# A change to a kernel

A Trainium2 kernel in raw Bass. Each change is traced through the code before it is run; then its result is given, and at the end why.

## The inputs

From the reference program:

~~~python
kernel_name = 'mk_cond_seq_d4_seqx_r8_0c1cfa'
~~~

The reference program's inputs, by name, type and shape:

~~~text
x: float32 [2, 512, 128]
cond_1024: float32 [2, 128]
fside_1x1xSxS_0: float32 [1, 1, 512, 512]
L0_cond_norm_g: float32 [128]
L0_cond_norm_b: float32 [128]
L0_cond_Wq: float32 [128, 128]
L0_cond_bq: float32 [128]
L0_cond_Wk: float32 [128, 128]
L0_cond_bk: float32 [128]
L0_cond_Wv: float32 [128, 128]
L0_cond_bv: float32 [128]
L0_cond_emb_W: float32 [128, 256]
L0_cond_emb_b: float32 [256]
L0_cond_sn_g: float32 [128]
L0_cond_sn_b: float32 [128]
L0_cond_out_W: float32 [128, 128]
L0_cond_out_b: float32 [128]
L1_cond_ada_w: float32 [128, 768]
L1_cond_ada_b: float32 [768]
L1_cond_ssm_w1: float32 [128, 128]
L1_cond_ssm_b1: float32 [128]
L1_cond_ssm_w2: float32 [128, 128]
L1_cond_ssm_b2: float32 [128]
L1_cond_ff_w1: float32 [128, 256]
L1_cond_ff_b1: float32 [256]
L1_cond_ff_w2: float32 [256, 128]
L1_cond_ff_b2: float32 [128]
L2_cond_norm1_g: float32 [128]
L2_cond_norm1_b: float32 [128]
L2_cond_Wq: float32 [128, 128]
L2_cond_Wk: float32 [128, 128]
L2_cond_Wv: float32 [128, 128]
L2_cond_Wo: float32 [128, 128]
L2_cond_norm2_g: float32 [128]
L2_cond_norm2_b: float32 [128]
L2_cond_W1: float32 [128, 512]
L2_cond_W2: float32 [512, 128]
L2_cond_ada_W: float32 [128, 768]
L2_cond_ada_b: float32 [768]
L3_cond_qkv_w: float32 [384, 128]
L3_cond_q_bias: float32 [128]
L3_cond_v_bias: float32 [128]
L3_cond_scale_mul: float32 [1, 16, 1, 1]
L3_cond_proj_w: float32 [128, 128]
L3_cond_proj_b: float32 [128]
L3_cond_fc1_w: float32 [512, 128]
L3_cond_fc1_b: float32 [512]
L3_cond_fc2_w: float32 [128, 512]
L3_cond_fc2_b: float32 [128]
L3_cond_ada_w: float32 [768, 128]
L3_cond_ada_b: float32 [768]
~~~

## The kernel

This version passes the check below. Parts that the changes do not touch are left out, as marked.

~~~python
from contextlib import ExitStack
import numpy as np
import concourse.bass as bass
from concourse import mybir
ALU = mybir.AluOpType
ACT = mybir.ActivationFunctionType
AX = mybir.AxisListType
F32 = mybir.dt.float32
F32R = mybir.dt.float32r
P = 128
B, T, H, DH = 2, 512, 16, 8
TT = T // P
HG = 4
NG = B * H // HG
NE = NG * HG * TT
GB = H // HG
SP = 32
# ... lines 18 to 23 stand in the diff
LAG = 24
LN_EPS = [1e-5, 1e-5, 1e-6, 1e-6, 1e-5, 1e-5, 1e-6, 1e-6]
NLN = len(LN_EPS)
LN_STATE = [0, None, 1, 2, 3, 4, 5, 6]
NMOD = 20
NUP = 7
NO_BIAS = (3, 4)
W_LOADS = [
    [("ones", 128), ("cond", 2), ("scales", 16), ("vec", 100), ("mod0", 256), ("ident", 128), ("blocks", 128), ("l0_q", 128),
     ("l0_k", 128), ("l0_v", 128), ("l0_bq", 128), ("l0_bv", 128), ("l0_o", 128)],
# ... lines 34 to 40 left out
for _name, _n in [("modb", NMOD), ("g", 2 * NLN), ("b", 2 * NLN), ("outb", 2 * NUP), ("eps", NLN), ("bk", 1),
                  ("l1_a", 1), ("l1_c", 2), ("l2_a", 0), ("l3_a", 4), ("l3_bq", 1), ("scale", 1)]:
# ... lines 43 to 45 left out
MLPS = [
    (2, 1, "l1_a", "l1_b", "l1_a", ACT.Gelu, 1),
    (3, 2, "l1_c", "l1_d", "l1_c", ACT.Gelu_apprx_tanh, 2),
# ... lines 49 to 55 stand in the diff
            return ctx.enter_context(nc.sbuf_tensor(name, shape, dt))
        def sem(name):
            return ctx.enter_context(nc.semaphore(name))
        wt, load_of = {}, {}
        tiles = []
        for n, cols in enumerate(W_LOADS):
            tile = sb(f"weights{n}", [P, sum(c for _, c in cols)])
# ... lines 63 to 69 left out
        ones, ident, blocks, sumsel = wt["ones"], wt["ident"], wt["blocks"], wt["sumsel"]
        state = [sb(f"state{k}", [P, B, T]) for k in range(2)]
        state_b = sb("state_b", [P, B, T])
        xc = sb("xc", [P, B, T])
        sq = sb("sq", [P, B, T])
        lnv = sb("lnv", [P, B, T])
        rstd = sb("rstd", [P, B, T])
        xn = sb("xn", [P, B, T])
        xm = sb("xm", [P, B, T])
        hid = sb("hid", [P, 4, B, T])
        silc = sb("silc", [P, 2])
# ... lines 81 to 87 left out
        qs = sb("qs", [P, B, T])
        qd = hid[:, 0]
        qe = hid[:, 1]
        qp = hid[:, 2]
        qmx = sb("qmx", [P, B, TT * H])
        qsum = sb("qsum", [P, B, TT * H])
        kmx = sb("kmx", [P, B, 4])
# ... lines 95 to 100 left out
        qh = [hid[:, t].bitcast(F32R) for t in range(2)]
        ql = [hid[:, 2 + t].bitcast(F32R) for t in range(2)]
        vx = sb("vx", [P, NG, TT, HG, SP])
        qg = [sb(f"qg{u}", [P, T], F32R) for u in range(RING)]
        kg = [sb(f"kg{u}", [P, HG, T], F32R) for u in range(RING)]
        diag = sb("diag", [P, T])
        mx = [sb(f"mx{u}", [P, TT * HG]) for u in range(2)]
        nmx = [sb(f"nmx{u}", [P, TT, 2, HG], F32R) for u in range(2)]
        mrow = [sb(f"mrow{u}", [HG * 2, T], F32R) for u in range(2)]
        prob = [sb(f"prob{n}", [P, 2, T]) for n in range(NPROB // 2)]
        osb = [sb(f"osb{u}", [P, T]) for u in range(2)]
        inv = [sb(f"inv{u}", [P, TT * HG]) for u in range(2)]
        onorm = hid[:, :, :, :].rearrange("p a b t -> p (a b) t")
        junk = [sb(f"junk{n}", [P, T]) for n in range(2)]
        ctxm = junk[0][:, 0:B * P].rearrange("p (b n) -> p b n", b=B)
# ... lines 116 to 130 stand in the diff
        ld_bq, ld_bk = sem("ld_bias_q"), sem("ld_bias_k")
        s_silc, s_modmm, s_mod, s_modok = sem("silu_cond"), sem("mod_products"), sem("mod_steps"), sem("mods_ready")
# ... lines 133 to 136 left out
        s_q0, s_k0, s_v0 = sem("l0_q"), sem("l0_k"), sem("l0_v")
        s_qstep, s_qd, s_qe, s_qp = sem("l0_q_steps"), sem("l0_q_shifted"), sem("l0_q_exp"), sem("l0_q_probs")
        s_kstep, s_kb, s_ke = sem("l0_k_steps"), sem("l0_k_shift"), sem("l0_k_exp")
# ... lines 140 to 142 left out
        s_rows = sem("rows_written")
        s_ones, s_qmul = sem("ones_rows"), sem("scale_clipped")
        att = []
        for a in range(3):
            att.append({n: sem(f"{n}{a}") for n in (
# ... lines 148 to 150 left out
            if a == 1:
                att[a]["b_score"] = sem("b_score1")
# ... lines 153 to 159 stand in the diff
                             "bias_shift_spread", "bias_k_shifted"))
        s_out = sem("out_written")
        def w(name, a=0, n=P):
            return wt[name][:, a:a + n]
# ... lines 164 to 169 left out
        def v1(name, k=0):
            return vec[:, VEC[name] + k:VEC[name] + k + 1]
# ... lines 172 to 176 left out
        def loaded(eng, name):
            eng.wait_ge(ld_w[load_of[name]], 16)
# ... lines 179 to 194 left out
        def _(sp):
            sp.dma_start(state[0][:, 0, :], xT[:, 0, :]).then_inc(ld_x[0], 16)
            sp.dma_start(tiles[0][:], loads[0]).then_inc(ld_w[0], 16)
            sp.dma_start(state[0][:, 1, :], xT[:, 1, :]).then_inc(ld_x[1], 16)
            for n in range(1, len(W_LOADS)):
                sp.dma_start(tiles[n][:], loads[n]).then_inc(ld_w[n], 16)
            sp.dma_start(bk_all[:], bias_k).then_inc(ld_bk, 16)
# ... lines 202 to 229 stand in the diff
                        for t in range(2):
# ... lines 231 to 236 stand in the diff
                    for i in range(NG):
                        if i + 2 < NG:
# ... lines 239 to 249 stand in the diff
            for b in range(B):
                x_ready(sp, NUP, b)
                sp.dma_start(out[:, b, :], state[NUP % 2][:, b, :]).then_inc(s_out, 16)
            sp.wait_ge(s_out, 16 * B)
        @block.tensor
        def _(pe):
            mm = nc.tensor.matmul
            def norm(n):
                for b in range(B):
                    if LN_STATE[n] is None:
                        pe.wait_ge(s_ysb, b + 1)
                        src = ysb
                    else:
                        x_ready(pe, LN_STATE[n], b)
                        src = state[LN_STATE[n] % 2]
                    mm(ps[:, b, :], ones, src[:, b, :], start=True, stop=True).then_inc(s_mean, 1)
                for b in range(B):
                    pe.wait_ge(s_sq, nth(n, b))
                    mm(ps[:, 2 + b, :], ones, sq[:, b, :], start=True, stop=True).then_inc(s_var, 1)
            def mlp(m):
                n, nb, w1, w2, _, _, _ = MLPS[m]
                base = mlp_base[m]
                for b in range(B):
# ... lines 273 to 282 stand in the diff
                for b in range(B):
                    for j in range(nb):
                        pe.wait_ge(s_hid, base + b * nb + j + 1)
                        last = mm(ps[:, b, :], w(w2, j * P), hid[:, j, b, :], start=(j == 0), stop=(j == nb - 1))
                    last.then_inc(s_m2, 1)
            def attention(a):
                s = att[a]
                def softmax(v):
                    s = att[v]
                    ring = 2 * BANKS if v == BOUNDED else BANKS
# ... lines 293 to 299 stand in the diff
                           start=True, stop=True).then_inc(s["a_score"], 1)
                    def turn_max(i):
# ... lines 302 to 306 left out
                        for qt in range(TT):
                            last = nc.tensor.transpose(ps[0:2 * HG, 7, qt * P:(qt + 1) * P],
                                                       nmx[i % 2][:, qt, :, :].rearrange("p t j -> p (t j)").bitcast(F32),
                                                       ident)
                        last.then_inc(s["m_turned"], 1)
                    def score(e):
# ... lines 313 to 319 stand in the diff
                            pe.wait_ge(s["b_exp"], e - ring + 1)
                        mm(ps[:, e % ring, :], kg[i % RING][:, j, kt * P:(kt + 1) * P], qg[i % RING][:],
                           start=True, stop=True).then_inc(s["b_raw"], 1)
                    def values(n):
                        i, kt = n // TT, n % TT
                        if v == BOUNDED:
                            pe.wait_ge(s["dv_biased"], 3 * (n + 1))
                            pe.wait_ge(s["gp_biased"], n + 1)
                        else:
                            pe.wait_ge(s["b_exp"], 4 * n + 4)
                        if kt == 0:
                            pe.wait_ge(att[a]["v_ready"], TT * (1 + i // GB))
                            if v == BOUNDED and i >= 2:
                                pe.wait_ge(s["o_norm"], i - 1)
                            if v != BOUNDED and i >= 1:
                                pe.wait_ge(s["o_copied"], i)
                        for j in range(HG):
                            last = mm(ps[SP * j:SP * (j + 1), out_bank(v, i), :], vx[:, i, kt, j, :], prob_of(4 * n + j),
                                      start=(kt == 0), stop=(kt == TT - 1))
                        last.then_inc(s["pv"], 1)
                    def turn_sums(i):
# ... lines 341 to 345 left out
                        for qt in range(TT):
                            last = mm(ps[:, turn_bank(v, i), qt * HG:(qt + 1) * HG], osb[i % 2][:, qt * P:(qt + 1) * P], sumsel,
                                      start=True, stop=True)
                        last.then_inc(s["o_sum"], 1)
                    def spread(i):
                        pe.wait_ge(s["o_inv"], i + 1)
                        if v != BOUNDED:
                            pe.wait_ge(s["m_row"], min(i + 3, NG))
                        for qt in range(TT):
                            for j in range(HG):
# ... lines 356 to 361 stand in the diff
                                turn_max(0)
                            a_block(n)
                    back = 13 if v == BOUNDED else ring + 3
                    for e in range(NE + back - 2):
                        i = e // 16
                        if e < NE:
                            score(e)
                        if v != BOUNDED and e + LAG < NE:
                            a_block(e + LAG)
                        if e >= back and (e - back) % 4 == 0:
# ... lines 372 to 377 stand in the diff
                            spread(i - 1)
                        if v == BOUNDED and e % 16 == 3 and 2 <= i:
# ... lines 380 to 382 left out
                    turn_sums(NG - 1)
                    spread(NG - 1)
                    for b in range(B):
                        for g in range(GB):
                            pe.wait_ge(s["o_norm"], b * GB + g + 1)
                            last = mm(ps[:, b, :], w(("l2_o", "l3_o")[a], g * P), onorm[:, b * GB + g, :],
                                      start=(g == 0), stop=(g == GB - 1))
                        last.then_inc(att[a]["proj"], 1)
                if a == 0:
                    for b in range(B):
# ... lines 393 to 399 left out
                        for t in range(TT):
                            last = mm(ps[:, b, t * P:(t + 1) * P], xm[:, b, t * P:(t + 1) * P], w("l2_v"),
                                      start=True, stop=True)
                        last.then_inc(s["v_mm"], 1)
                else:
                    for b in range(B):
                        pe.wait_ge(s_ln, nth(6, b))
                        for n, name in enumerate(("l3_q", "l3_k")):
                            mm(ps[:, 4 + 2 * b + n, :], w(name), xm[:, b, :], start=True, stop=True).then_inc(s["qkv"], 1)
                        for t in range(TT):
                            last = mm(ps[:, b, t * P:(t + 1) * P], xm[:, b, t * P:(t + 1) * P], w("l3_v"),
                                      start=True, stop=True)
# ... lines 412 to 418 stand in the diff
                    by_bound(pe, softmax)
# ... lines 420 to 431 stand in the diff
                    last = mm(ps[:, 4 + b, t * P:(t + 1) * P], xm[:, b, t * P:(t + 1) * P], w("l0_q"), start=True, stop=True)
                last.then_inc(s_q0, 1)
                for t in range(TT):
# ... lines 435 to 440 stand in the diff
                for t in range(TT):
                    last = nc.tensor.transpose(ps[:, 6 + b, t * P:(t + 1) * P], ke[:, b, t * P:(t + 1) * P], ident)
                last.then_inc(s_ktT, 1)
            for b in range(B):
                pe.wait_ge(s_ktok, b + 1)
                pe.wait_ge(s_vtok, b + 1)
                for t in range(TT):
                    last = mm(ps[:, b, 0:P], ktok[:, b, t * P:(t + 1) * P], vtok[:, b, t * P:(t + 1) * P],
                              start=(t == 0), stop=(t == TT - 1))
                last.then_inc(s_ctx, 1)
            for b in range(B):
                pe.wait_ge(s_qp, b + 1)
                for t in range(TT):
                    last = nc.tensor.transpose(ps[:, 4 + b, t * P:(t + 1) * P], qp[:, b, t * P:(t + 1) * P], ident)
                last.then_inc(s_qTp, 1)
            for b in range(B):
                pe.wait_ge(s_qT, b + 1)
                pe.wait_ge(s_ctxm, b + 1)
                mm(ps[:, 2 + b, :], ctxm[:, b, :], qT[:, b, :], start=True, stop=True).then_inc(s_y, 1)
            norm(1)
            for b in range(B):
                pe.wait_ge(s_silh, b + 1)
# ... lines 463 to 472 stand in the diff
            attention(0)
            norm(5)
            mlp(2)
            norm(6)
            loaded(pe, "l3_q")
            attention(1)
            norm(7)
            mlp(3)
# ... lines 481 to 487 stand in the diff
                    if LN_STATE[n] is None:
                        dv.wait_ge(s_ysb, b + 1)
# ... lines 490 to 497 stand in the diff
                    V.tensor_tensor(xn[:, b, :], xc[:, b, :], rstd[:, b, :], ALU.mult).then_inc(s_xnn, 1)
                    dv.wait_ge(s_xnn, nth(n, b))
                    V.tensor_scalar(xm[:, b, :], xn[:, b, :], ln_a[:, n, b:b + 1], ln_b[:, n, b:b + 1],
                                    ALU.mult, ALU.add).then_inc(s_ln, 1)
            def update(k, ready, base):
                for b in range(B):
                    dv.wait_ge(ready, base + b + 1)
                    if k in NO_BIAS:
                        x_ready(dv, k, b)
                        src = state[k % 2]
                    else:
                        dv.wait_ge(s_xb, [0, 1, 2, None, None, 3, 4][k] * 2 + b + 1)
                        src = state_b
                    V.scalar_tensor_tensor(out=state[(k + 1) % 2][:, b, :], in0=ps[:, b, :], scalar=gate[:, k, b:b + 1],
                                           in1=src[:, b, :], op0=ALU.mult, op1=ALU.add).then_inc(s_x, 1)
            def split_pair(s, b, t, src, ready, count):
                dv.wait_ge(ready, count)
                dv.wait_ge(s["hi"], 2 * b + t + 1)
                V.tensor_tensor(ql[t][:, b, :], src, qh[t][:, b, :].bitcast(F32), ALU.subtract).then_inc(s["lo"], 1)
            def attention(a):
                s = att[a]
                if a == 0:
                    for b in range(B):
                        for n, (name, dst) in enumerate((("qcos", xc), ("qsin", sq), ("cos", lnv), ("sin", rstd))):
# ... lines 522 to 542 stand in the diff
                        for t in range(TT):
                            V.tensor_tensor(vx[:, b * GB:(b + 1) * GB, t, :, 0:DH],
# ... lines 545 to 562 stand in the diff
                        i, c = n // 16, n % 16
                        dv.wait_ge(s["a_score"], n + 1)
                        dst = mx[i % 2][:, c:c + 1]
                        bank = ps[:, BANKS + n % BANKS, :]
                        if v == 0:
                            V.tensor_reduce(dst, bank, AX.X, ALU.max).then_inc(s["a_max"], 1)
# ... lines 569 to 596 left out
                    if v != BOUNDED:
# ... lines 598 to 605 left out
                        for e in range(NE - LAG, NE):
                            if v == 1:
                                add_bias(e)
# ... lines 609 to 617 stand in the diff
                    else:
                        for n in range(NE // HG):
# ... lines 620 to 624 left out
                            V.tensor_tensor(pair[:], pair[:], bk_sb[kt].unsqueeze(1).to_broadcast([P, 2, T]),
                                            ALU.mult).then_inc(s["dv_biased"], 2)
                            dv.wait_ge(s["b_exp"], 4 * n + 4)
                            V.tensor_tensor(prob_of(4 * n + 2), prob_of(4 * n + 2), bk_sb[kt],
                                            ALU.mult).then_inc(s["dv_biased"], 1)
# ... lines 630 to 633 left out
                        normalise(NG - 2)
                        invert(NG - 1)
                        normalise(NG - 1)
                if a == 0:
# ... lines 638 to 671 stand in the diff
            V.tensor_scalar(smax[:, 1:2], smax[:, 0:1], float(np.log(BOUND)), None, ALU.is_gt).then_inc(s_flag0, 1)
            dv.wait_ge(ld_w[0], 16)
            V.tensor_copy(ln_a[:, 0, :], vec[:, VEC["g"]:VEC["g"] + 2]).then_inc(s_modok, 1)
            V.tensor_copy(ln_b[:, 0, :], vec[:, VEC["b"]:VEC["b"] + 2]).then_inc(s_modok, 1)
# ... lines 676 to 681 stand in the diff
                            ALU.add).then_inc(s_mod, 1)
            dv.wait_ge(s_mod, 1)
            V.tensor_scalar(scale1[:], mods[:, 0:7, :], 1.0, None, ALU.add).then_inc(s_mod, 1)
            V.tensor_copy(gate[:, 1:NUP, :], mods[:, 14:20, :]).then_inc(s_mod, 1)
            dv.wait_ge(s_mod, 3)
            V.tensor_tensor(ln_a[:, 1:NLN, :], scale1[:],
                            vec[:, VEC["g"] + 2:VEC["g"] + 2 * NLN].rearrange("p (n b) -> p n b", b=B),
                            ALU.mult).then_inc(s_modok, 1)
            V.tensor_tensor(ln_t[:], scale1[:], vec[:, VEC["b"] + 2:VEC["b"] + 2 * NLN].rearrange("p (n b) -> p n b", b=B),
                            ALU.mult).then_inc(s_mod, 1)
            dv.wait_ge(s_modok, 3)
            V.tensor_tensor(gate_b[:], gate[:], vec[:, VEC["outb"]:VEC["outb"] + 2 * NUP].rearrange("p (n b) -> p n b", b=B),
                            ALU.mult).then_inc(s_modok, 1)
# ... lines 695 to 718 stand in the diff
                                ps[:, b, :].rearrange("p (t n) -> p t n", t=TT),
                                wt["l0_bv"].unsqueeze(1).to_broadcast([P, TT, P]), ALU.add).then_inc(s_vtok, 1)
            for b in range(B):
                dv.wait_ge(s_qe, b + 1)
                V.tensor_reduce(qsum[:, b, :], qe[:, b, :].rearrange(h8, d=DH), AX.X, ALU.add).then_inc(s_qstep, 1)
                dv.wait_ge(s_qstep, 2 * b + 5)
                V.reciprocal(qsum[:, b, :], qsum[:, b, :]).then_inc(s_qstep, 1)
                dv.wait_ge(s_qstep, 2 * b + 6)
                V.tensor_tensor(qp[:, b, :].rearrange(h8, d=DH), qe[:, b, :].rearrange(h8, d=DH),
                                qsum[:, b, :].unsqueeze(2).to_broadcast([P, TT * H, DH]), ALU.mult).then_inc(s_qp, 1)
            for b in range(B):
                dv.wait_ge(s_ke, b + 1)
                V.reciprocal(kmx[:, b, 0:1], kmx[:, b, 3:4]).then_inc(s_kstep, 1)
                dv.wait_ge(s_kstep, b + 5)
                dv.wait_ge(s_ctx, b + 1)
                V.scalar_tensor_tensor(out=ctxm[:, b, :], in0=ps[:, b, 0:P], scalar=kmx[:, b, 0:1], in1=blocks,
                                       op0=ALU.mult, op1=ALU.mult).then_inc(s_ctxm, 1)
            for b in range(B):
                dv.wait_ge(s_qTp, b + 1)
                V.tensor_copy(qT[:, b, :], ps[:, 4 + b, :]).then_inc(s_qT, 1)
# ... lines 739 to 747 stand in the diff
            update(3, att[0]["proj"], 0)
            norm(5)
            update(4, s_m2, 4)
            norm(6)
            attention(1)
            update(5, att[1]["proj"], 0)
            norm(7)
            update(6, s_m2, 6)
        @block.scalar
        def _(act):
            A = nc.scalar.activation
            def log_exp_table():
                nc.scalar.preload_act_table_set("natural_log_exp_and_others")
            def norm(n):
                log_exp_table()
                for b in range(B):
                    act.wait_ge(s_xc, nth(n, b))
                    A(sq[:, b, :], xc[:, b, :], ACT.Square).then_inc(s_sq, 1)
                for b in range(B):
                    act.wait_ge(s_var, nth(n, b))
                    A(lnv[:, b, :], ps[:, 2 + b, :], ACT.Ln, bias=v1("eps", n)).then_inc(s_lnv, 1)
                    act.wait_ge(s_lnv, nth(n, b))
                    A(rstd[:, b, :], lnv[:, b, :], ACT.Exp, scale=-0.5).then_inc(s_rstd, 1)
            def mlp(m):
                _, nb, _, _, bias, func, _ = MLPS[m]
                base = mlp_base[m]
                for b in range(B):
                    for j in range(nb):
                        act.wait_ge(s_m1, base + b * nb + j + 1)
                        A(hid[:, j, b, :], ps[:, 4 + (b * nb + j) % 4, :], func,
                          bias=v1(bias, j) if bias else 0.0).then_inc(s_hid, 1)
            def attention(a):
                s = att[a]
                if a == 0:
                    for n in range(4):
# ... lines 783 to 815 stand in the diff
                    def m_row(i):
# ... lines 817 to 819 left out
                        A(mrow[i % 2][:], ps[0:2 * HG, 7, :], ACT.Copy).then_inc(s["m_row"], 1)
# ... lines 821 to 885 left out
            norm(5)
            mlp(2)
            norm(6)
            act.wait_ge(s_qmul, 1)
            attention(1)
            norm(7)
            mlp(3)
        @block.gpsimd
        def _(gp):
# ... lines 895 to 902 stand in the diff
            G.tensor_scalar(qmul[:, 0:1], v1("scale"), float(np.log(100.0)), None, ALU.min).then_inc(s_qmul, 1)
            def biased(k):
                for b in range(B):
                    x_ready(gp, k, b)
                    G.tensor_scalar(state_b[:, b, :], state[k % 2][:, b, :], gate_b[:, k, b:b + 1], None,
                                    ALU.add).then_inc(s_xb, 1)
            def attention(a):
                s = att[a]
# ... lines 911 to 929 left out
def kernel(**inputs):
# ... lines 931 to 956 left out
    mod = np.stack([E[l][:, j] for l, j in order], 1)
# ... lines 958 to 960 left out
        return np.stack([c for c in cols for _ in range(B)], 1)
# ... lines 962 to 983 left out
    qkv = d["L3_cond_qkv_w"].T
    parts = {
# ... lines 986 to 993 left out
        "l3_q": qkv[:, :P], "l3_k": qkv[:, P:2 * P], "l3_v": qkv[:, 2 * P:], "l3_bv": wide(d["L3_cond_v_bias"]),
        "l3_o": strips(d["L3_cond_proj_w"].T), "l3_a": d["L3_cond_fc1_w"].T, "l3_b": blocked(d["L3_cond_fc2_w"].T),
    }
    arrays = {"xT": np.ascontiguousarray(d["x"].transpose(2, 0, 1))}
    for n, cols in enumerate(W_LOADS):
        arrays[f"weights{n}_in"] = np.ascontiguousarray(np.concatenate([parts[name] for name, _ in cols], 1))
# ... lines 1000 to 1009 stand in the diff
~~~

## The check

Each version is built for the chip and then run in the instruction-level simulator with its race detector on. The run must end, and the outputs must be finite and agree with the reference within bounds. A version can fail by a data race, a semaphore race, a deadlock, NaN or inf, wrong values, a read of memory that it has not written, or a refusal by the build. The simulator fills memory that was never written with NaN and refuses most reads of bytes that still belong to an earlier tile.

## Change 1, to the kernel above

~~~diff
--- before.py
+++ after.py
@@ -18,6 +18,7 @@
 SPLIT = 3 * DH
 SHIFT = SPLIT + 2
 RING = 3
+LN_SCALE, ROOT_LN_SCALE = 2.0 ** 16, 2.0 ** 8
 NPROB = 16
 BOUND, BIAS_RANGE = 60.0, 80.0
 BANKS = 3
@@ -49,7 +50,7 @@
     (5, 4, "l2_a", "l2_b", None, ACT.Gelu, 4),
     (7, 4, "l3_a", "l3_b", "l3_a", ACT.Gelu_apprx_tanh, 6),
 ]
-def build(nc, xT, loads, bias_q, bias_k, const_rows, out):
+def build(nc, xT, loads, bias_q, bias_k, rows_q, rows_k, out):
     ctx = ExitStack()
     with ctx:
         def sb(name, shape, dt=F32):
@@ -116,15 +117,16 @@
         bq_sb = wt["mod"][:, 0:TT * T].rearrange("p (q n) -> p q n", q=TT)
         bk_all = sb("bias_k", [P, TT, T])
         bk_sb = [bk_all[:, t, :] for t in range(TT)]
-        qmul = sb("qmul", [P, 2])
+        qmul = sb("qmul", [P, 3])
         flag = sb("flag", [1, 1], mybir.dt.int32)
         smax = sb("smax", [1, 3])
         bmax = sb("bmax", [P, TT])
         bmin = sb("bmin", [P, TT])
         brange = sb("brange", [P, TT])
-        over = sb("over", [P, 2])
+        over = sb("over", [P, 1])
         over_all = sb("over_all", [P, 1])
-        scratch = {(a, t): nc.dram_tensor(f"split_{t}{a}", [NG, HG, SHIFT, T], F32).ap() for a in range(2) for t in "qk"}
+        scratch = {(a, t): nc.dram_tensor(f"split_{t}{a}", [NG, HG, SP if t == "q" else SHIFT, T], F32).ap()
+                   for a in range(2) for t in "qk"}
         ps = ctx.enter_context(nc.psum_tensor("ps", [P, 8, T], F32))
         ld_x = [sem(f"ld_x{b}") for b in range(B)]
         ld_w = [sem(f"ld_w{n}") for n in range(len(W_LOADS))]
@@ -153,7 +155,7 @@
             if a < 2:
                 att[a] |= {n: sem(f"{n}{a}") for n in (
                     "qkv", "rot", "qsum", "hi", "lo", "split_w0", "split_w1", "v_mm", "v_ready", "proj", "t1", "t2", "qf",
-                    "nrm")}
+                    "nrm", "q_scale", "ln")}
         BOUNDED = 2
         s_flag0, s_over, s_flag, s_bmax, s_bshift, s_bdiag, s_bspread, s_bks = (
             sem(n) for n in ("flag_steps", "over_bounds_summed", "flag", "bias_max", "bias_shifted", "bias_diag",
@@ -202,28 +204,30 @@
             sp.wait_ge(s_modmm, 1)
             sp.dma_start(bq_sb, bias_q).then_inc(ld_bq, 16)
             for a in range(2):
-                for t, value in enumerate("qk"):
-                    sp.dma_start(scratch[a, value][:, :, SPLIT:SHIFT, :].rearrange("i j r n -> (i j) r n"),
-                                 const_rows[t]).then_inc(s_rows, 16)
+                for t, rows in (("q", rows_q), ("k", rows_k)):
+                    sp.dma_start(scratch[a, t][:, :, SPLIT:, :].rearrange("i j r n -> (i j) r n"), rows).then_inc(s_rows, 16)
             for a in range(2):
                 s = att[a]
-                for b in range(B):
+                def send(b):
                     for t in range(2):
-                        sp.wait_ge(s["lo"], 2 * b + t + 1)
+                        sp.wait_ge(att[a]["lo"], 2 * b + t + 1)
                         rows = [(qh, 0), (qh, 1), (ql, 2)] if t == 0 else [(qh, 0), (ql, 1), (qh, 2)]
                         for half, r in rows:
                             dst = scratch[a, "qk"[t]][b * GB:(b + 1) * GB, :, r * DH:(r + 1) * DH, :]
                             sp.dma_start(dst.rearrange("g j d n -> (g j) d n"),
-                                         half[t][:, b, :].bitcast(F32)).then_inc(s[f"split_w{b}"], 16)
+                                         half[t][:, b, :].bitcast(F32)).then_inc(att[a][f"split_w{b}"], 16)
                 def groups(v):
                     s = att[v]
                     def stage(i):
                         if i >= RING:
                             sp.wait_ge(s["b_raw"], 16 * (i - RING + 1))
+                        if i % GB == 0:
+                            sp.wait_ge(att[a][f"split_w{i // GB}"], 16 * 6)
+                        done = s[f"stage{i % RING}"]
+                        sp.dma_start(qg[i % RING][:].bitcast(F32),
+                                     scratch[a, "q"][i].rearrange("j r n -> (j r) n")).then_inc(done, 16)
                         for j in range(HG):
                             rows = slice(SP * j, SP * j + SHIFT)
-                            done = s[f"stage{i % RING}"]
-                            sp.dma_start(qg[i % RING][rows, :].bitcast(F32), scratch[a, "q"][i, j]).then_inc(done, 16)
                             sp.dma_start(kg[i % RING][rows, j, :].bitcast(F32), scratch[a, "k"][i, j]).then_inc(done, 16)
                     def stage_m(i):
                         sp.wait_ge(s["m_row"], i + 1)
@@ -231,6 +235,7 @@
                             sp.dma_start(qg[i % RING][SPLIT + t::SP, :].bitcast(F32),
                                          mrow[i % 2][t * HG:(t + 1) * HG, :].bitcast(F32)).then_inc(s[f"mrow_in{i % 2}"], 16)
                     stage(0)
+                    send(1)
                     stage(1)
                     if v != BOUNDED:
                         stage_m(0)
@@ -239,11 +244,10 @@
                             stage(i + 2)
                         if v != BOUNDED and i + 1 < NG:
                             stage_m(i + 1)
-                sp.wait_ge(s["split_w0"], 16 * 6)
-                sp.wait_ge(s["split_w1"], 16 * 6)
+                send(0)
                 sp.wait_ge(s_rows, 64)
                 if a == 0:
-                    sp.wait_ge(s_ones, 6)
+                    sp.wait_ge(s_ones, RING)
                     groups(0)
                 else:
                     by_bound(sp, groups)
@@ -273,10 +277,6 @@
                     pe.wait_ge(s_ln, nth(n, b))
                     for j in range(nb):
                         c = b * nb + j
-                        if m == 1 and c == 2:
-                            pe.wait_ge(s_flag, 1)
-                        if m == 1 and c == 3:
-                            pe.wait_ge(s_bks, TT)
                         if c >= 4:
                             pe.wait_ge(s_hid, base + c - 3)
                         mm(ps[:, 4 + c % 4, :], w(w1, j * P), xm[:, b, :], start=True, stop=True).then_inc(s_m1, 1)
@@ -293,7 +293,7 @@
                     def a_block(n):
                         i, qt, j = n // 16, n % 16 // 4, n % 4
                         if n % 16 == 0:
-                            pe.wait_ge(s[f"stage{i % RING}"], 2 * HG * 16 * (i // RING + 1))
+                            pe.wait_ge(s[f"stage{i % RING}"], (1 + HG) * 16 * (i // RING + 1))
                         if n >= BANKS:
                             pe.wait_ge(s["a_max"], n - BANKS + 1)
                         mm(ps[:, BANKS + n % BANKS, :], qg[i % RING][:, qt * P:(qt + 1) * P], kg[i % RING][:, j, :],
@@ -313,7 +313,7 @@
                         i, kt, j = e // 16, e % 16 // 4, e % 4
                         if e % 16 == 0:
                             if v == BOUNDED:
-                                pe.wait_ge(s[f"stage{i % RING}"], 2 * HG * 16 * (i // RING + 1))
+                                pe.wait_ge(s[f"stage{i % RING}"], (1 + HG) * 16 * (i // RING + 1))
                             else:
                                 pe.wait_ge(s[f"mrow_in{i % 2}"], 32 * (i // 2 + 1))
                         if e >= ring:
@@ -356,6 +356,9 @@
                                 wide = inv[i % 2][:, qt * HG + j:qt * HG + j + 1].to_broadcast([P, SP])
                                 last = mm(ps[SP * j:SP * (j + 1), turn_bank(v, i), qt * P:(qt + 1) * P], wide, ident, start=True, stop=True)
                         last.then_inc(s["o_spread"], 1)
+                    pe.wait_ge(att[a]["rot"], (8, 2)[a])
+                    pe.wait_ge(att[a]["qf"], 4)
+                    pe.wait_ge(att[a]["v_ready"], B * TT)
                     if v != BOUNDED:
                         for n in range(LAG):
                             if n == 20:
@@ -372,6 +375,11 @@
                             values((e - back) // 4)
                         if v != BOUNDED and e % 16 == 11 and i + 1 < NG:
                             turn_max(i + 1)
+                        if v == 0 and e == NE - 8:
+                            pe.wait_ge(s_bdiag, TT)
+                            mm(ps[:, BANKS, :], ones, diag[:], start=True, stop=True).then_inc(s_bspread, 1)
+                            pe.wait_ge(s_flag0, 3)
+                            mm(ps[:, BANKS + 1, 0:1], ones, over_all[:], start=True, stop=True).then_inc(s_over, 1)
                         if v != BOUNDED and e % 16 == 6 and 1 <= i < NG:
                             turn_sums(i - 1)
                         if v != BOUNDED and e % 16 == 14 and 1 <= i < NG:
@@ -412,7 +420,9 @@
                         last.then_inc(s["v_mm"], 1)
                     for n in range(4):
                         pe.wait_ge(s["t1"], n + 1)
-                        mm(ps[:, 4 + n, :], blocks, (xc, sq)[n % 2][:, n // 2, :], start=True, stop=True).then_inc(s["qsum"], 1)
+                        if n >= 2:
+                            pe.wait_ge(s["t2"], n - 1)
+                        mm(ps[:, 2 + n % 2, :], blocks, (xc, sq)[n % 2][:, n // 2, :], start=True, stop=True).then_inc(s["qsum"], 1)
                 if a == 0:
                     softmax(0)
                 else:
@@ -420,12 +430,6 @@
             loaded(pe, "ones")
             pe.wait_ge(s_silc, 1)
             norm(0)
-            for j in range(NMOD):
-                if j == 2:
-                    loaded(pe, "mod")
-                wj = w("mod0", j * P) if j < 2 else w("mod", (j - 2) * P)
-                last = mm(ps[:, 7, 2 * j:2 * j + 2], wj, silc[:], start=True, stop=True)
-            last.then_inc(s_modmm, 1)
             for b in range(B):
                 pe.wait_ge(s_ln, nth(0, b))
                 for t in range(TT):
@@ -435,6 +439,12 @@
                     last = mm(ps[:, b, t * P:(t + 1) * P], xm[:, b, t * P:(t + 1) * P], w("l0_v"), start=True, stop=True)
                 last.then_inc(s_v0, 1)
                 mm(ps[:, 2 + b, :], w("l0_k"), xm[:, b, :], start=True, stop=True).then_inc(s_k0, 1)
+            for j in range(NMOD):
+                if j == 2:
+                    loaded(pe, "mod")
+                wj = w("mod0", j * P) if j < 2 else w("mod", (j - 2) * P)
+                last = mm(ps[:, 7, 2 * j:2 * j + 2], wj, silc[:], start=True, stop=True)
+            last.then_inc(s_modmm, 1)
             pe.wait_ge(s_mod, 1)
             for b in range(B):
                 pe.wait_ge(s_ke, b + 1)
@@ -463,10 +473,6 @@
                 mm(ps[:, b, :], w("l0_o"), silh[:, b, :], start=True, stop=True).then_inc(s_o0, 1)
             norm(2)
             mlp(0)
-            pe.wait_ge(s_bdiag, TT)
-            mm(ps[:, 7, :], ones, diag[:], start=True, stop=True).then_inc(s_bspread, 1)
-            pe.wait_ge(s_flag0, 3)
-            mm(ps[:, 6, 0:1], ones, over_all[:], start=True, stop=True).then_inc(s_over, 1)
             norm(3)
             mlp(1)
             norm(4)
@@ -481,7 +487,7 @@
         @block.vector
         def _(dv):
             V = nc.vector
-            def norm(n, meanwhile=None):
+            def norm(n):
                 for b in range(B):
                     dv.wait_ge(s_mean, nth(n, b))
                     src = ysb if LN_STATE[n] is None else state[LN_STATE[n] % 2]
@@ -490,8 +496,6 @@
                     else:
                         x_ready(dv, LN_STATE[n], b)
                     V.tensor_tensor(xc[:, b, :], src[:, b, :], ps[:, b, :], ALU.subtract).then_inc(s_xc, 1)
-                if meanwhile:
-                    meanwhile()
                 for b in range(B):
                     dv.wait_ge(s_rstd, nth(n, b))
                     dv.wait_ge(s_xc, nth(n, b))
@@ -522,21 +526,14 @@
                             dv.wait_ge(s["qkv"], 4 * b + n + 1)
                             V.tensor_tensor(dst[:, b, :], ps[:, 4 + n, :], wt[name], ALU.mult).then_inc(s["rot"], 1)
                         for t in range(2):
-                            src = (xn, junk[b])[t]
                             dst = xn[:, b, :] if t == 0 else junk[b][:]
                             dv.wait_ge(s["rot"], 4 * b + 2 * t + 2)
                             x1, x2 = ((xc, sq), (lnv, rstd))[t]
                             V.tensor_tensor(dst, x1[:, b, :], x2[:, b, :], ALU.add).then_inc(s["qf"], 1)
-                            split_pair(s, b, t, dst, s["qf"], 2 * b + t + 1)
-                        dv.wait_ge(s["v_mm"], b + 1)
-                        if b == 0:
-                            dv.wait_ge(s_ones, 8)
-                        for t in range(TT):
-                            V.tensor_copy(vx[:, b * GB:(b + 1) * GB, t, :, 0:DH],
-                                          ps[:, b, t * P:(t + 1) * P].rearrange("p (g j d) -> p g j d", g=GB, j=HG)
-                                          ).then_inc(s["v_ready"], 1)
+                        for t in range(2):
+                            split_pair(s, b, t, xn[:, b, :] if t == 0 else junk[b][:], s["qf"], 2 * b + t + 1)
                 else:
-                    for b in range(B):
+                    def values(b):
                         dv.wait_ge(s["v_mm"], b + 1)
                         if b == 0:
                             dv.wait_ge(att[0]["pv"], NE // HG)
@@ -545,18 +542,27 @@
                                             ps[:, b, t * P:(t + 1) * P].rearrange("p (g j d) -> p g j d", g=GB, j=HG),
                                             wt["l3_bv"].rearrange("p (g j d) -> p g j d", g=GB, j=HG),
                                             ALU.add).then_inc(s["v_ready"], 1)
-                    for n in range(4):
-                        b, t = n // 2, n % 2
-                        dv.wait_ge(s["qsum"], n + 1)
-                        V.tensor_scalar((lnv, rstd)[t][:, b, :], ps[:, 4 + n, :], 1e-24, None, ALU.max).then_inc(s["t2"], 1)
-                    for n in range(4):
-                        b, t = n // 2, n % 2
-                        dv.wait_ge(s["nrm"], n + 1)
-                        src = (xn, qs)[t][:, b, :]
-                        dv.wait_ge(s["rot"], n + 1)
-                        V.scalar_tensor_tensor(out=src, in0=src, scalar=(qmul[:, 1:2], 1.0)[t], in1=(lnv, rstd)[t][:, b, :],
-                                               op0=ALU.mult, op1=ALU.mult).then_inc(s["qf"], 1)
-                        split_pair(s, b, t, src, s["qf"], n + 1)
+                    for b in range(B):
+                        for t in range(2):
+                            dv.wait_ge(s["qsum"], 2 * b + t + 1)
+                            V.tensor_scalar((lnv, rstd)[t][:, b, :], ps[:, 2 + t, :], 1e-24, None,
+                                            ALU.max).then_inc(s["t2"], 1)
+                        if b == 0:
+                            dv.wait_ge(s["q_scale"], 1)
+                            V.tensor_scalar(qmul[:, 2:3], qmul[:, 1:2], ROOT_LN_SCALE, None, ALU.mult).then_inc(s["q_scale"], 1)
+                            dv.wait_ge(s["q_scale"], 2)
+                        for t in range(2):
+                            n = 2 * b + t
+                            dv.wait_ge(s["nrm"], n + 1)
+                            if t == 0:
+                                dv.wait_ge(s["rot"], b + 1)
+                            src = xn[:, b, :] if t == 0 else ps[:, 5 + 2 * b, :]
+                            V.scalar_tensor_tensor(out=(xn, qs)[t][:, b, :], in0=src,
+                                                   scalar=(qmul[:, 2:3], ROOT_LN_SCALE)[t], in1=(lnv, rstd)[t][:, b, :],
+                                                   op0=ALU.mult, op1=ALU.mult).then_inc(s["qf"], 1)
+                        for t in range(2):
+                            split_pair(s, b, t, (xn, qs)[t][:, b, :], s["qf"], 2 * b + t + 1)
+                        values(b)
                 def softmax(v):
                     s = att[v]
                     def maximum(n):
@@ -609,9 +615,14 @@
                             if e == NE - 22:
                                 invert(NG - 3)
                             if e == NE - 12:
+                                if v == 0:
+                                    bias_maxima()
+                                    bias_range()
                                 normalise(NG - 3)
                             if e == NE - 6:
                                 invert(NG - 2)
+                        if v == 0:
+                            bias_shift()
                         normalise(NG - 2)
                         invert(NG - 1)
                         normalise(NG - 1)
@@ -638,34 +649,33 @@
                     softmax(0)
                 else:
                     by_bound(dv, softmax)
-            def bias_shift():
+            def bias_maxima():
                 dv.wait_ge(ld_bq, 16)
                 V.tensor_reduce(bmax[:], bq_sb, AX.X, ALU.max).then_inc(s_bmax, 1)
                 dv.wait_ge(s_bmax, 1)
                 for t in range(TT):
                     V.tensor_scalar(diag[:, t * P:(t + 1) * P], ident, bmax[:, t:t + 1], float(P),
                                     ALU.mult, ALU.mult).then_inc(s_bdiag, 1)
+            def bias_range():
                 V.tensor_reduce(bmin[:], bq_sb, AX.X, ALU.min).then_inc(s_bmax, 1)
+                dv.wait_ge(s_bmax, 2)
+                V.tensor_tensor(brange[:], bmax[:], bmin[:], ALU.subtract).then_inc(s_bmax, 1)
+                dv.wait_ge(s_bmax, 3)
+                V.tensor_reduce(over[:], brange[:], AX.X, ALU.max).then_inc(s_bmax, 1)
+                dv.wait_ge(s_bmax, 4)
+                V.tensor_scalar(over_all[:], over[:], BIAS_RANGE, None, ALU.is_gt).then_inc(s_flag0, 1)
+            def bias_shift():
                 for t in range(TT):
-                    dv.wait_ge(s_bmax, 2)
                     V.tensor_scalar(bq_sb[:, t, :], bq_sb[:, t, :], bmax[:, t:t + 1], None,
                                     ALU.subtract).then_inc(s_bshift, 1)
-                V.tensor_tensor(brange[:], bmax[:], bmin[:], ALU.subtract).then_inc(s_bmax, 1)
-                dv.wait_ge(s_bmax, 3)
-                V.tensor_reduce(over[:, 0:1], brange[:], AX.X, ALU.max).then_inc(s_bmax, 1)
-                dv.wait_ge(s_bmax, 4)
-                V.tensor_scalar(over_all[:], over[:, 0:1], BIAS_RANGE, None, ALU.is_gt).then_inc(s_flag0, 1)
-            def choose_path():
-                dv.wait_ge(s_over, 1)
-                V.tensor_tensor(smax[:, 2:3], ps[0:1, 6, 0:1], smax[:, 1:2], ALU.add).then_inc(s_flag0, 1)
-                dv.wait_ge(s_flag0, 4)
-                V.tensor_scalar(flag[:], smax[:, 2:3], 0.0, None, ALU.is_gt).then_inc(s_flag, 1)
-            def bias_shift_k():
-                choose_path()
                 dv.wait_ge(s_bspread, 1)
                 dv.wait_ge(ld_bk, 16)
                 for t in range(TT):
-                    V.tensor_tensor(bk_sb[t], bk_sb[t], ps[:, 7, :], ALU.subtract).then_inc(s_bks, 1)
+                    V.tensor_tensor(bk_sb[t], bk_sb[t], ps[:, BANKS, :], ALU.subtract).then_inc(s_bks, 1)
+                dv.wait_ge(s_over, 1)
+                V.tensor_tensor(smax[:, 2:3], ps[0:1, BANKS + 1, 0:1], smax[:, 1:2], ALU.add).then_inc(s_flag0, 1)
+                dv.wait_ge(s_flag0, 4)
+                V.tensor_scalar(flag[:], smax[:, 2:3], 0.0, None, ALU.is_gt).then_inc(s_flag, 1)
             dv.wait_ge(ld_w[0], 16)
             V.tensor_reduce(smax[:, 0:1], wt["scales"][0:1, :], AX.X, ALU.max).then_inc(s_flag0, 1)
             dv.wait_ge(s_flag0, 1)
@@ -676,6 +686,24 @@
             V.tensor_copy(gate[:, 0, :], wt["cond"]).then_inc(s_modok, 1)
             dv.wait_ge(s_modok, 2)
             norm(0)
+            for b in range(B):
+                dv.wait_ge(s_k0, b + 1)
+                V.tensor_reduce(kmx[:, b, 0:1], ps[:, 2 + b, :], AX.X, ALU.max).then_inc(s_kstep, 1)
+                dv.wait_ge(s_kstep, 2 * b + 1)
+                V.tensor_tensor(kmx[:, b, 1:2], kmx[:, b, 0:1], v1("bk"), ALU.add).then_inc(s_kstep, 1)
+                dv.wait_ge(s_kstep, 2 * b + 2)
+                V.tensor_tensor(kmx[:, b, 2:3], v1("bk"), kmx[:, b, 1:2], ALU.subtract).then_inc(s_kb, 1)
+            h8 = "p (h d) -> p h d"
+            for b in range(B):
+                dv.wait_ge(s_q0, b + 1)
+                V.tensor_tensor(qs[:, b, :].rearrange("p (t n) -> p t n", t=TT),
+                                ps[:, 4 + b, :].rearrange("p (t n) -> p t n", t=TT),
+                                wt["l0_bq"].unsqueeze(1).to_broadcast([P, TT, P]), ALU.add).then_inc(s_qstep, 1)
+                dv.wait_ge(s_qstep, 2 * b + 1)
+                V.tensor_reduce(qmx[:, b, :], qs[:, b, :].rearrange(h8, d=DH), AX.X, ALU.max).then_inc(s_qstep, 1)
+                dv.wait_ge(s_qstep, 2 * b + 2)
+                V.tensor_tensor(qd[:, b, :].rearrange(h8, d=DH), qs[:, b, :].rearrange(h8, d=DH),
+                                qmx[:, b, :].unsqueeze(2).to_broadcast([P, TT * H, DH]), ALU.subtract).then_inc(s_qd, 1)
             dv.wait_ge(s_modmm, 1)
             V.tensor_tensor(mods[:], ps[:, 7, 0:2 * NMOD].rearrange("p (m b) -> p m b", b=B),
                             vec[:, VEC["modb"]:VEC["modb"] + NMOD].unsqueeze(2).to_broadcast([P, NMOD, B]),
@@ -695,24 +723,6 @@
             dv.wait_ge(s_mod, 4)
             V.tensor_tensor(ln_b[:, 1:NLN, :], ln_t[:], mods[:, 7:14, :], ALU.add).then_inc(s_modok, 1)
             for b in range(B):
-                dv.wait_ge(s_k0, b + 1)
-                V.tensor_reduce(kmx[:, b, 0:1], ps[:, 2 + b, :], AX.X, ALU.max).then_inc(s_kstep, 1)
-                dv.wait_ge(s_kstep, 2 * b + 1)
-                V.tensor_tensor(kmx[:, b, 1:2], kmx[:, b, 0:1], v1("bk"), ALU.add).then_inc(s_kstep, 1)
-                dv.wait_ge(s_kstep, 2 * b + 2)
-                V.tensor_tensor(kmx[:, b, 2:3], v1("bk"), kmx[:, b, 1:2], ALU.subtract).then_inc(s_kb, 1)
-            h8 = "p (h d) -> p h d"
-            for b in range(B):
-                dv.wait_ge(s_q0, b + 1)
-                V.tensor_tensor(qs[:, b, :].rearrange("p (t n) -> p t n", t=TT),
-                                ps[:, 4 + b, :].rearrange("p (t n) -> p t n", t=TT),
-                                wt["l0_bq"].unsqueeze(1).to_broadcast([P, TT, P]), ALU.add).then_inc(s_qstep, 1)
-                dv.wait_ge(s_qstep, 2 * b + 1)
-                V.tensor_reduce(qmx[:, b, :], qs[:, b, :].rearrange(h8, d=DH), AX.X, ALU.max).then_inc(s_qstep, 1)
-                dv.wait_ge(s_qstep, 2 * b + 2)
-                V.tensor_tensor(qd[:, b, :].rearrange(h8, d=DH), qs[:, b, :].rearrange(h8, d=DH),
-                                qmx[:, b, :].unsqueeze(2).to_broadcast([P, TT * H, DH]), ALU.subtract).then_inc(s_qd, 1)
-            for b in range(B):
                 dv.wait_ge(s_v0, b + 1)
                 dv.wait_ge(s_var, nth(0, b))
                 V.tensor_tensor(vtok[:, b, :].rearrange("p (t n) -> p t n", t=TT),
@@ -739,9 +749,9 @@
             dv.wait_ge(s_modok, 6)
             norm(1)
             update(0, s_o0, 0)
-            norm(2, bias_shift)
+            norm(2)
             update(1, s_m2, 0)
-            norm(3, bias_shift_k)
+            norm(3)
             update(2, s_m2, 2)
             norm(4)
             attention(0)
@@ -783,33 +793,31 @@
                         b, t = n // 2, n % 2
                         act.wait_ge(s["qf"], n + 1)
                         A(qh[t][:, b, :], xn[:, b, :] if t == 0 else junk[b][:], ACT.Copy).then_inc(s["hi"], 1)
+                        if t == 1:
+                            act.wait_ge(s["v_mm"], b + 1)
+                            act.wait_ge(s_ones, RING + 2)
+                            for tile in range(TT):
+                                A(vx[:, b * GB:(b + 1) * GB, tile, :, 0:DH],
+                                  ps[:, b, tile * P:(tile + 1) * P].rearrange("p (g j d) -> p g j d", g=GB, j=HG),
+                                  ACT.Copy).then_inc(s["v_ready"], 1)
                 else:
                     act.wait_ge(s_ln, nth(6, B - 1))
-                    for n in range(4):
-                        b, t = n // 2, n % 2
-                        act.wait_ge(s["qkv"], n + 1)
-                        if t == 0:
-                            A((xn, qs)[t][:, b, :], ps[:, 4 + n, :], ACT.Identity, bias=v1("l3_bq")).then_inc(s["rot"], 1)
-                        else:
-                            A((xn, qs)[t][:, b, :], ps[:, 4 + n, :], ACT.Copy).then_inc(s["rot"], 1)
-                        act.wait_ge(s["rot"], n + 1)
-                        A((xc, sq)[t][:, b, :], (xn, qs)[t][:, b, :], ACT.Square).then_inc(s["t1"], 1)
-                    for n in range(4):
-                        b, t = n // 2, n % 2
-                        act.wait_ge(s["t2"], n + 1)
-                        A((xc, sq)[t][:, b, :], (lnv, rstd)[t][:, b, :], ACT.Sqrt).then_inc(s["t1"], 1)
-                    log_exp_table()
-                    A(qmul[:, 1:2], qmul[:, 0:1], ACT.Exp).then_inc(s["t1"], 1)
-                    for n in range(4):
-                        b, t = n // 2, n % 2
-                        act.wait_ge(s["t1"], 5 + n)
-                        A((xc, sq)[t][:, b, :], (xc, sq)[t][:, b, :], ACT.Ln).then_inc(s["t1"], 1)
-                        act.wait_ge(s["t1"], 10 + n)
-                        A((lnv, rstd)[t][:, b, :], (xc, sq)[t][:, b, :], ACT.Exp, scale=-1.0).then_inc(s["nrm"], 1)
-                    for n in range(4):
-                        b, t = n // 2, n % 2
-                        act.wait_ge(s["qf"], n + 1)
-                        A(qh[t][:, b, :], (xn, qs)[t][:, b, :], ACT.Copy).then_inc(s["hi"], 1)
+                    A(qmul[:, 1:2], qmul[:, 0:1], ACT.Exp).then_inc(s["q_scale"], 1)
+                    for b in range(B):
+                        for t in range(2):
+                            act.wait_ge(s["qkv"], 2 * b + t + 1)
+                            A((xc, sq)[t][:, b, :], ps[:, 4 + 2 * b + t, :], ACT.Square,
+                              bias=v1("l3_bq") if t == 0 else 0.0).then_inc(s["t1"], 1)
+                        A(xn[:, b, :], ps[:, 4 + 2 * b, :], ACT.Identity, bias=v1("l3_bq")).then_inc(s["rot"], 1)
+                        for t in range(2):
+                            n = 2 * b + t
+                            act.wait_ge(s["t2"], n + 1)
+                            A((xc, sq)[t][:, b, :], (lnv, rstd)[t][:, b, :], ACT.Ln, scale=LN_SCALE).then_inc(s["ln"], 1)
+                            act.wait_ge(s["ln"], n + 1)
+                            A((lnv, rstd)[t][:, b, :], (xc, sq)[t][:, b, :], ACT.Exp, scale=-0.5).then_inc(s["nrm"], 1)
+                        for t in range(2):
+                            act.wait_ge(s["qf"], 2 * b + t + 1)
+                            A(qh[t][:, b, :], (xn, qs)[t][:, b, :], ACT.Copy).then_inc(s["hi"], 1)
                 def softmax(v):
                     s = att[v]
                     ring = 2 * BANKS if v == BOUNDED else BANKS
@@ -895,8 +903,6 @@
             G = nc.gpsimd
             for u in range(RING):
                 G.memset(kg[u][:].bitcast(F32), 0.0).then_inc(s_ones, 1)
-            for u in range(RING):
-                G.memset(qg[u][:].bitcast(F32), 0.0).then_inc(s_ones, 1)
             G.memset(vx[:, :, :, :, DH:DH + 1], 1.0).then_inc(s_ones, 1)
             G.memset(vx[:, :, :, :, DH + 1:SP], 0.0).then_inc(s_ones, 1)
             gp.wait_ge(ld_w[0], 16)
@@ -1000,10 +1006,12 @@
     bias = d["fside_1x1xSxS_0"][0, 0]
     arrays["bias_by_query"] = np.ascontiguousarray(bias.reshape(TT, P, T).transpose(1, 0, 2))
     arrays["bias_by_key"] = np.ascontiguousarray(bias.T.reshape(TT, P, T).transpose(1, 0, 2))
-    arrays["const_rows"] = np.stack([np.zeros((NG * HG, 2, T), f), np.ones((NG * HG, 2, T), f)])
+    arrays["rows_q"] = np.zeros((NG * HG, SP - SPLIT, T), f)
+    arrays["rows_k"] = np.ones((NG * HG, SHIFT - SPLIT, T), f)
     nc = bacc.Bacc("TRN2", target_bir_lowering=False, num_devices=1)
     ap = {n: nc.dram_tensor(n, a.shape, F32, kind="ExternalInput").ap() for n, a in arrays.items()}
     out = nc.dram_tensor("outT", [P, B, T], F32, kind="ExternalOutput").ap()
-    build(nc, ap["xT"], [ap[f"weights{n}_in"] for n in range(len(W_LOADS))], ap["bias_by_query"], ap["bias_by_key"], ap["const_rows"], out)
+    build(nc, ap["xT"], [ap[f"weights{n}_in"] for n in range(len(W_LOADS))], ap["bias_by_query"], ap["bias_by_key"], ap["rows_q"],
+          ap["rows_k"], out)
     r = run_bass_kernel_spmd(nc, [arrays], core_ids=[0])
     return np.ascontiguousarray(r.results[0]["outT"].transpose(1, 2, 0))
~~~

### Trace

1. Hunks in order, no judgement.
 - Constants LN_SCALE 2^16 and ROOT_LN_SCALE 2^8; `build` takes `rows_q`, `rows_k`.
 - `qmul` is 3 wide, `over` 1 wide; q scratch has 32 rows, k scratch 26. New semaphores `q_scale`, `ln`.
 - SP: `send(0)`, then `stage(0)`, `send(1)`, `stage(1)`. `split_w1` is awaited only in `stage(4)`. `qg` is loaded by one DMA.
 - PE: flag and bks waits leave `mlp(1)`; stage counts become 5 DMAs; waits for rot, qf, v_ready precede softmax. Bias matmuls move to banks 3 and 4 at e = 120. `qsum` uses banks 2 and 3; mod products move after q/k/v.
 - DVE: a=0 value copies leave; a=1 normalisation runs per b; bias work is split and moved; q/k statistics move before the mods.
 - ACT: copies values for a=0; Ln/Exp replaces Sqrt. Pool: `qg` memsets leave. Host: new row arrays.

2. Does `qg` lose its zero rows? The q scratch is [8,4,32,512]. Sends fill rows 0 to 23 and `rows_q` fills 24 to 31 with shape (32,8,512). `(j r)` gives 128 partitions, so every row is written. `kg` rows 26 to 31 of a strip still come from the memsets, and `s_ones` ≥ RING = 3 covers these first three increments. ACT asks for 5 = 3 + 2 memsets. The count per stage is (1+4)*16 = 80, matching one q and four k DMAs. All agree.

3. Can `stage_m` collide with the full `qg` load? `m_row` for i follows that group's `a_block`s, which wait for 80*(i//3+1). The load has landed first.

4. Startup moves. PE writes k to banks 2 and 3, q to 4 and 5, v to 0 and 1, then mod to 7. The DVE k/q statistics need only `s_k0` and `s_q0`, so no cycle arises. PE waits `s_mod` ≥ 1 before transposing into banks 6 and 7. `s_kstep` reaches 4 and `s_qstep` 4 before the later waits of 5. These close.

5. Attention a=1. ACT squares b=0, PE sums to banks 2 and 3, and DVE clips. PE's n=2 waits `t2` ≥ 1 and n=3 waits `t2` ≥ 2, so the bank reads are over. ACT's Ln overwrites `xc` after `t2`, hence after PE read it. DVE takes raw k from bank 5+2b, the bank of product 4+2b+1, after `nrm`, which follows `qkv`; one PSUM input is legal. Arithmetic: exp(-0.5 ln(65536x)) * 256 = x^-0.5. `q_scale` ≥ 1 can only be ACT's increment, since DVE's follows that wait. Softmax waits rot 2, qf 4, v_ready 8, covering banks 0 to 7.

6. Attention a=0. The value copies are ACT's, on banks 0 and 1, after `v_mm` b+1. DVE's `lo` needs only `hi`, issued before that wait. `rot` 8 and `v_ready` 8 are reached. The later DVE rewrite of `vx` waits `att[0]["pv"]` = 32, which is after PE's reads. No fault here.

7. Bias matmuls. The last `a_block`, 127, is issued at e = 103; banks 3 and 4 last hold n = 126 and 127. PE at e = 120 waits `s_bdiag` 4, produced by DVE at its e = 116, after all maxima. `s_flag0` is 2 at the start and 3 after `over_all`. DVE's `bias_shift` waits on PE's e = 120, and PE up to there needs DVE's `invert(5)` and perhaps `normalise(5)`, both ahead of `bias_shift`. No cycle. Later use of banks 3 and 4 follows DVE's norms. The bodies of `out_bank` and `turn_bank` are left out.

8. The removed joint wait on `split_w1`: what did it protect? `qh`/`ql` are views of `hid`, and so is `onorm = hid[...]rearrange("p (a b) t")`. Group i of `onorm` is `hid[:, i//2, i%2]`. Group 0 overlays `qh[0]` for b=0, covered by `stage(0)`'s wait of 96 on `split_w0`. Group 1 overlays `qh[0][:, 1]`, which `send(1)` reads; that completion is `split_w1`, now first awaited in `stage(4)`.

9. Unbounded paths: is `normalise(1)` after `stage(4)`? `spread(1)` falls at e = 46. `a_block(64)` is issued at e = 40 and waits `stage1` ≥ 160, the DMAs of `stage(4)`. SP issued those after `split_w1` = 96. Thus the write follows the reads for v = 0 and v = 1.

10. Bounded path, v = 2: there are no `a_block`s. Group 4 is first needed by `score(64)`. With back = 13, `values(12)` runs at e = 61, with i = 3 and kt = 0, and waits `o_norm` ≥ 2. So `normalise(1)` must complete before PE issues `score(64)`, and that stage wait cannot order it. Stages 1 to 3 wait for no `split_w1`; `stage(2)` and `stage(3)` only load groups below GB. So the printed waits give no edge from the completion of `send(1)`'s reads to DVE's write of `hid[:, 0, 1]`.

11. Does queue position save it? `stage(1)` is issued after `send(1)` on the same SP queue. The Trainium skill's DMA page says that completion is not FIFO per issuing engine, and names the completion semaphore as the ordering to rely on. It also says that within one queue of one SDMA engine a later completion implies that earlier reads finished, so the chip would probably read good bytes; a detector that counts semaphores need not grant this. The body of `normalise` is left out, but the diff adds no wait to it, and the old joint wait made one unnecessary.

12. Is v = 2 taken? The flag needs a scale above log 60 or a bias range above 80; ordinary drawn values would leave it at zero. The inputs are not printed.

13. Weighing: values, counts and cycles close. The one open place is DVE's `onorm` group 1 write against `send(1)`'s DMA read of `qh[0][:, 1]` in the bounded path. The forecast is a data race, held with moderate confidence because of the hidden body and queue treatment.

Verdict before the run: it fails with a data race (chance of passing: 42 in 100).

### Result

The version passed the check.

## Why change 1 passed

A near version failed with a data race:

~~~text
PsumBankConflict: PSUM bank conflict (core 0): PE WRITE(ps) and the earlier DVE READ(ps) both use PSUM bank 4, partitions 0-31, and nothing orders them: the earlier instruction is DVE instruction #83 and engine PE is only synchronized with DVE instructions through #82.
Prior Instruction I-3399 : DVE TensorTensor wait:S[qkv0]>=5 out=[dt.float32@xc_set+512:[[1024, 128], [1, 512]]] in=[dt.float32@ps_set+2048:[[4096, 128], [1, 512]], dt.float32@weights2_set+1024:[[4228, 128], [1, 512]]] op=AluOpType.mult  update:S[rot0]++1
[cut]
~~~

From that version to this one:

~~~diff
--- before.py
+++ after.py
@@ -357,4 +357,7 @@
                                 last = mm(ps[SP * j:SP * (j + 1), turn_bank(v, i), qt * P:(qt + 1) * P], wide, ident, start=True, stop=True)
                         last.then_inc(s["o_spread"], 1)
+                    pe.wait_ge(att[a]["rot"], (8, 2)[a])
+                    pe.wait_ge(att[a]["qf"], 4)
+                    pe.wait_ge(att[a]["v_ready"], B * TT)
                     if v != BOUNDED:
                         for n in range(LAG):
~~~

The easiest place to break is the start of `attention(0)`'s softmax on PE. Before the change, SP waited for both `split_w0` and `split_w1` before any `stage`, so group 0's operands implied that batch 1's rotary work was over. Now `stage(0)` waits only for `split_w0`, and `send(1)` follows it. Group 0's load therefore says nothing about DVE's batch 1 reads.

The near version's message shows the result. The prior DVE multiply waits `S[qkv0]>=5` and reads `ps_set+2048`; 2048/512 is bank 4. This is b = 1, n = 0 of the `rot` multiplies. The PE writer is cut off, but it is likely `a_block(1)`, which writes bank `BANKS + n % BANKS` = 4.

In the passing version `pe.wait_ge(att[a]["rot"], (8, 2)[a])` needs all eight multiplies for a = 0, covering banks 4 to 7. `v_ready` 8 covers ACT's value copies from banks 0 and 1. For a = 1, `rot` 2 and `qf` 4 close the reads of banks 4 to 7 and of `qsum` banks 2 and 3, and `v_ready` closes banks 0 and 1. The deciding rule is the message's: two engines on one PSUM bank and partitions need an order. The skill's PSUM page says the same per bank and quadrant.

On a chip. No chip run of this version is shown, and a pass in the simulator leaves that open.

The trace in hindsight. Steps 10 and 11 turned a missing semaphore edge into the forecast. The concern was `send(1)` reading `qh[0][:, 1]` before DVE writes `onorm` group 1. Step 11 quoted the DMA page's rule that a later completion implies earlier reads finished, then set it aside. Both DMAs spread over 16 engines: the send's slowest dimensions are 128 and 16, and the full `qg` load's are 128 and 128. PE's `score(16)` waits `stage1` ≥ 80, which includes the `qg` load issued after `send(1)`. By that rule the reads are over on each engine. The pass agrees, though how the detector treats the queue is not printed.

Step 12 gave the flag's conditions correctly but left open which value selects v = 2: `flag` is set when a bound is exceeded, so a flag of zero likely selects `BOUNDED`, and with ordinary values the path probably did run; the body of `by_bound` is left out.

Step 8 asked what the joint wait protected but looked only at `hid`. It also protected PSUM from batch 1 readers; steps 5 and 6 listed the replacing waits without making that link.

To carry over. When a joint wait is split so that consumers start after the first batch, list every PSUM bank the second batch still reads and find the wait before its next writer. For a DMA that only reads the bytes, check engine spread and same-queue order before calling the overwrite a race.
